# A change to a kernel

A Trainium2 kernel in raw Bass. Each change is traced through the code before it is run; then its result is given, and at the end why.

## The inputs

From the reference program:

~~~python
kernel_name = 'mk_xattn_seq_d4_seqx_r4_c736e4'
~~~

The reference program's inputs, by name, type and shape:

~~~text
x: float32 [8, 512, 256]
ctx_1024: float32 [8, 512, 256]
mask_SxS_fc0: float32 [512, 512]
L0_xattn_ln1_g: float32 [256]
L0_xattn_ln1_b: float32 [256]
L0_xattn_attn_qkv_w: float32 [768, 256]
L0_xattn_attn_qkv_b: float32 [768]
L0_xattn_attn_proj_w: float32 [256, 256]
L0_xattn_attn_proj_b: float32 [256]
L0_xattn_ln2_g: float32 [256]
L0_xattn_ln2_b: float32 [256]
L0_xattn_q_w: float32 [256, 256]
L0_xattn_q_b: float32 [256]
L0_xattn_k_w: float32 [256, 256]
L0_xattn_k_b: float32 [256]
L0_xattn_v_w: float32 [256, 256]
L0_xattn_v_b: float32 [256]
L0_xattn_ca_proj_w: float32 [256, 256]
L0_xattn_ca_proj_b: float32 [256]
L0_xattn_ln3_g: float32 [256]
L0_xattn_ln3_b: float32 [256]
L0_xattn_fc_w: float32 [1024, 256]
L0_xattn_fc_b: float32 [1024]
L0_xattn_proj_w: float32 [256, 1024]
L0_xattn_proj_b: float32 [256]
L1_xattn_Wq: float32 [256, 256]
L1_xattn_bq: float32 [256]
L1_xattn_Wk: float32 [256, 256]
L1_xattn_bk: float32 [256]
L1_xattn_Wv: float32 [256, 256]
L1_xattn_bv: float32 [256]
L1_xattn_Wo: float32 [256, 256]
L1_xattn_bo: float32 [256]
L1_xattn_ln_gamma: float32 [256]
L1_xattn_ln_beta: float32 [256]
L2_xattn_attn_ln_w: float32 [256]
L2_xattn_attn_ln_b: float32 [256]
L2_xattn_q_w: float32 [256, 256]
L2_xattn_q_b: float32 [256]
L2_xattn_k_w: float32 [256, 256]
L2_xattn_v_w: float32 [256, 256]
L2_xattn_v_b: float32 [256]
L2_xattn_o_w: float32 [256, 256]
L2_xattn_o_b: float32 [256]
L2_xattn_cross_ln_w: float32 [256]
L2_xattn_cross_ln_b: float32 [256]
L2_xattn_cq_w: float32 [256, 256]
L2_xattn_cq_b: float32 [256]
L2_xattn_ck_w: float32 [256, 256]
L2_xattn_cv_w: float32 [256, 256]
L2_xattn_cv_b: float32 [256]
L2_xattn_co_w: float32 [256, 256]
L2_xattn_co_b: float32 [256]
L2_xattn_mlp_ln_w: float32 [256]
L2_xattn_mlp_ln_b: float32 [256]
L2_xattn_fc1_w: float32 [1024, 256]
L2_xattn_fc1_b: float32 [1024]
L2_xattn_fc2_w: float32 [256, 1024]
L2_xattn_fc2_b: float32 [256]
L3_xattn_ln_g: float32 [256]
L3_xattn_ln_b: float32 [256]
L3_xattn_wq: float32 [256, 1024]
L3_xattn_bq: float32 [1024]
L3_xattn_wkv: float32 [256, 2048]
L3_xattn_bkv: float32 [2048]
L3_xattn_wo: float32 [1024, 256]
L3_xattn_bo: float32 [256]
~~~

## The kernel

This version passes the check below. Parts that the changes do not touch are left out, as marked.

~~~python
from contextlib import ExitStack
import numpy as np
import concourse.bass as bass
from concourse import mybir
F32 = mybir.dt.float32
F32R = mybir.dt.float32r
BF16 = mybir.dt.bfloat16
ALU = mybir.AluOpType
ACT = mybir.ActivationFunctionType
AX = mybir.AxisListType
P = 128
NB = 8
S = 512
E = 256
NT = S // P
NC = E // P
H = 16
HD = E // H
HS = 64
F = 4 * E
NF = F // P
EPS = 1e-5
NEG = -1e30
SELF0, CROSS0, MLP0, CROSS1, SELF2, CROSS2, MLP2, SELF3 = range(8)
ATTN = {SELF0: (False, True, False), CROSS0: (True, False, False), CROSS1: (True, False, False),
        SELF2: (False, False, True), CROSS2: (True, False, False)}
ATTN_NO = {s: n for n, s in enumerate(ATTN)}
CROSS_NO = {CROSS0: 0, CROSS1: 1, CROSS2: 2}
MLP_NO = {MLP0: 0, MLP2: 1}
UNITS = 2 * NB
G = 4
ROWS = 3 * HD + 2
R3 = H // 4
UNITS3 = R3 * NB
C_G, C_B = 0, 16
C_Q, C_K = 32, 42
C_Q3, C_K3 = 52, 60
C_V, C_F = 68, 76
N_COLS = 92
R_V, R_O = 0, 5
N_ROWS = 13
C_ID, C_MQ, C_MK = 0, P, 2 * P
BASE = 1
WCOLS = 4096
def program(nc, x_in, ctx_in, ctx_rows_in, masks_in, shapes_in, cols_in, rows_in, wts, out):
    es = ExitStack()
    with es:
        def sb(name, shape, dt=F32):
            return es.enter_context(nc.sbuf_tensor(name, shape, dt))
        def pb(name):
            return es.enter_context(nc.psum_tensor(name, [P, 512], F32))
        def sem(name):
            return es.enter_context(nc.semaphore(name))
        X = sb("X", [P, NB * NT, E])
        W = [sb("W_even", [P, WCOLS]), sb("W_odd", [P, WCOLS])]
        stk = sb("stk", [P, 32, S], F32R)
        misc = sb("misc", [P, 8, 512])
        V = sb("V", [P, 2, NT * H * 32])
        Pr = sb("Pr", [P, 2, G, S])
# ... lines 60 to 66 stand in the diff
        cols = sb("cols", [P, N_COLS])
        brow = sb("brow", [P, 2, 2, E])
        ident = sb("ident", [P, P])
        shpb = sb("shpb", [P, 3 * P], BF16)
        st6 = sb("st6", [P, NT, 6])
        mv = sb("mv", [P, NT, 2])
# ... lines 73 to 81 left out
        AT3 = misc
# ... lines 83 to 85 left out
        V3 = Vf[:, 0:v3_n].rearrange("p (a t h c) -> p a t h c", a=2, t=NT, h=G)
        cT = Vf[:, v3_n:v3_n + NC * S].rearrange("p (c n) -> p c n", c=NC)
        ones3 = Vf[:, v3_n + NC * S:v3_n + NC * S + HS]
        h1T = V[:, :, :].rearrange("p a (b n) -> p (a b) n", n=S)
        ones = XH[:, 0, 0:P]
        shp = XH[:, 0:2, :].rearrange("p a n -> p (a n)")[:, 0:3 * P]
# ... lines 92 to 97 stand in the diff
        LA = pb("LA")
        LB = pb("LB")
        LBt = LB[:, :].rearrange("p (t n) -> p t n", t=2)
        LAt = LA[:, :].rearrange("p (t n) -> p t n", t=2)
        FR = [MX[0], MX[1], ST[0], ST[1]]
        x_loaded, consts_in = sem("x_loaded"), sem("consts_in")
        w_in = [sem(f"w_in{s}") for s in range(8)]
        w3_late = sem("w3_late")
        masks_loaded = sem("masks_loaded")
        ctx_rows_loaded = sem("ctx_rows_loaded")
        ctx_in_sem = [sem("ctx_even"), sem("ctx_odd")]
        brow_in = [sem("brow_even"), sem("brow_odd")]
        shapes_done, pool_ready = sem("shapes_done"), sem("pool_ready")
        quant = sem("quant")
# ... lines 112 to 119 stand in the diff
        mrow_in = [sem("mrow_in0"), sem("mrow_in1")]
# ... lines 121 to 139 stand in the diff
        pool_init, ones_set = sem("pool_init"), sem("ones_set")
        def wait(eng, s, v):
# ... lines 142 to 147 stand in the diff
                eng.wait_ge(pool_ready, 1)
            for s, v in pairs:
                wait(eng, s, v)
        def brow_count(s):
# ... lines 152 to 168 left out
        J_T, J_K, J_Q, J_V, JOBS = 0, (2, 6), (3, 7), 4, 8
# ... lines 170 to 183 left out
        def job3(v, r, b, name, n=0):
            first = isinstance(v, int) and v == -2
            at = dict(v=0, tc=0 if first else 2, tx=2 if first else 4, kq=(0 if first else 2) + (4 if r == 2 else 0))[name]
            return jobs3(v, r, b) + at + n
        def norm3(b, which):
            return NB * SELF3 + 2 * b + which
        block = es.enter_context(nc.Block())
        @block.sync
        def _(sp):
# ... lines 193 to 210 left out
            def attention(s):
                cross, causal, addmask = ATTN[s]
                n = ATTN_NO[s]
                def slot(u, c, b, p, on):
                    half, U, GB = c % 2, UNITS * n + u, NB * n + b
                    if cross and half == 0 and on["op"] and on["a"]:
                        sp.wait_ge(la_full, JOBS * (GB - 1) + J_K[1] + 1)
# ... lines 218 to 224 stand in the diff
                            max_rows(U, half, 1)
                    if on["b"]:
                        move(U, half, 0, GB)
# ... lines 228 to 243 stand in the diff
                    sp.dma_start(stk[lo_p:lo_p + 2, G * g:G * g + G, :].bitcast(F32),
                                 mrows[32 * g:32 * g + 2 * G, :]).then_inc(mrow_in[g], 16)
                def move(U, half, g, GBu):
                    waits(sp, (ov_evac, 2 * U + g + 1),
                          (at_ready, BASE + U - 1),
# ... lines 249 to 257 left out
            def layer3(s):
                for part in (2, 3):
                    sp.dma_start(W[0][:, 2048 * (part - 2):2048 * (part - 1)],
                                 wts[s][:, 2048 * part:2048 * part + 2048]).then_inc(w3_late, 16)
                def load_ctx_rows(b):
                    sp.dma_start(XH[:, :, :], ctx_rows_in[:, bass.ds(NT * b, NT), :]).then_inc(ctx_rows_loaded, 16)
                def slot(v, r, b, on):
                    par = r % 2
                    if r == 1 and on["ln"]:
# ... lines 267 to 279 stand in the diff
                        sp.dma_start(stk[HS:HS + 2, at:at + G, :].bitcast(F32),
                                     mrows[32 * (1 - par):32 * (1 - par) + 2 * G, :]).then_inc(mrow3_in, 16)
                    if on["op"] and r == 0:
                        store(b - 1)
                def store(b):
                    sp.wait_ge(x_done, NB * s + b + 1)
# ... lines 286 to 306 left out
        def _(pe):
            def mm(o, l, r, start=True, stop=True):
                return nc.tensor.matmul(o, l, r, start=start, stop=stop)
# ... lines 310 to 313 left out
            def turn_tiles(c, bank):
                for t in range(NT):
                    last = nc.tensor.transpose(bank[:, P * t:P * t + P], XH[:, t, P * c:P * c + P], ident[:, :])
                return last
            def attention(s):
# ... lines 319 to 321 left out
                def slot(u, c, b, p, on):
                    half, par = c % 2, c // 2
                    U, GB = UNITS * n + u, NB * n + b
                    b1, GB1 = b + 1, NB * n + b + 1
# ... lines 326 to 332 stand in the diff
                            if on["m"]:
                                max_tile(U + 1, 1 - half, i, j)
                            if on["b"]:
                                score_tile(U, half, i, j)
# ... lines 337 to 413 left out
                def project_out(GBo, j, turned):
                    pe.wait_ge(at_ready, BASE + 2 * (GBo + 1))
                    wait(pe, mt_evac, turned)
                    wait(pe, op_evac, BASE + 2 * GBo + j)
                    for t in range(2):
                        tok = slice(P * (2 * j + t), P * (2 * j + t) + P)
                        for k in range(2):
                            last = mm(LBt[:, t, :], raw[:, k, tok], wo_[:, k, :], k == 0, k == 1)
                    last.then_inc(op_full, 1)
                run_slots(pe, slot)
            def mlp(s):
# ... lines 425 to 432 left out
                def batch(b, more):
# ... lines 434 to 443 left out
                    for j in range(2):
                        wait(pe, pr_evac, 2 * (MB - 1) + j + 1)
                        for t in range(2):
                            tok = slice(P * (2 * j + t), P * (2 * j + t) + P)
                            for f in range(NF):
                                last = mm(OV[j][:, E * t:E * t + E], h1T[:, f, tok], wp[:, f, :], f == 0, f == NF - 1)
# ... lines 450 to 454 left out
                batch(NB - 1, False)
            def layer3(s):
                w_q = W[1][:, 0:2048].rearrange("p (c o) -> p c o", c=NC)
                w_k = W[1][:, 2048:4096].rearrange("p (c o) -> p c o", c=NC)
                w_v = W[0][:, 0:2048].rearrange("p (c o) -> p c o", c=NC)
# ... lines 460 to 475 stand in the diff
                                max_tile(v + 1, 1 - par, h, qt)
                            if on["b"]:
                                score_tile(v, par, i, kt)
                        if on["b"] and i > 0:
                            values(v, par, i - 1)
                        elif on["tail"] and i == 0:
                            values(v - 1, 1 - par, 3)
                        if i == 0 and on["v"]:
                            for j in range(2):
                                la(job3(v, r, b, "v", j))
                                for t in range(2):
                                    tok = slice(P * (2 * j + t), P * (2 * j + t) + P)
                                    rv = (r + 1) % R3
                                    for c in range(NC):
                                        last = mm(LAt[:, t, :], cT[:, c, tok], w_v[:, c, E * rv:E * rv + E], c == 0, c == NC - 1)
# ... lines 491 to 499 stand in the diff
                            bl = 2 * ((r + 2) % R3) + i - 2
                            for kind, w in ((0, w_k), (1, w_q)):
                                la(job3(v, r, b, "kq", 2 * (i - 2) + kind))
                                source = (cT, hT)[kind]
# ... lines 504 to 509 stand in the diff
                        wait(pe, op3_evac, BASE + 2 * b)
                        for t in range(NT):
                            last = nc.tensor.transpose(LB[0:2 * G, P * t:P * t + P],
                                                       mhl[:, 1 - par, 0, t, :].bitcast(F32), ident[:, :])
                        last.then_inc(mt3_full, 1)
# ... lines 515 to 521 left out
                def max_tile(v, par, h, qt):
                    at, k_n = 16 * v + 4 * h + qt, P * (qt + 1)
                    wait(pe, mx3_red, at - 1)
                    bank, q = MX[qt % 2], 16 * par
# ... lines 526 to 529 left out
                def score_tile(v, par, h, kt):
                    at, q0 = 16 * v + 4 * h + kt, P * kt
                    wait(pe, ex3_done, at - 1)
                    bank, q = ST[kt % 2], 16 * par
                    tok = slice(P * kt, P * kt + P)
                    mm(bank[:, q0:S], stk[:, q + 8 + h, tok], stk[:, q + h, q0:S], True, False)
# ... lines 536 to 547 stand in the diff
                    turned = v + 1 if not isinstance(v, int) or v < UNITS3 else UNITS3
                    pe.wait_ge(mt3_evac, turned)
                    wait(pe, op3_evac, BASE + 2 * b + j)
                    for t in range(2):
                        tok = slice(P * (2 * j + t), P * (2 * j + t) + P)
                        for k in range(8):
                            last = mm(LBt[:, t, :], AT3[:, k, tok], w_o[:, k, :], k == 0, k == 7)
                    last.then_inc(op3_full, 1)
                run_slots3(pe, slot)
            pe.wait_ge(shapes_done, 1)
            pe.wait_ge(pool_ready, 1)
# ... lines 559 to 564 stand in the diff
                        pe.wait_ge(ones_set, 1)
                        mm(LA[:, 0:4], ones, qabs[:, :]).then_inc(quant_pe, 1)
                        pe.wait_ge(quant, QUANT_STEPS)
                    pe.wait_ge(v_ones, 2 if s >= CROSS1 else 1)
                    attention(s)
                elif s in MLP_NO:
                    mlp(s)
                else:
                    layer3(s)
        @block.scalar
        def _(act):
# ... lines 576 to 578 left out
            def attention(s):
                cross, causal, addmask = ATTN[s]
                n = ATTN_NO[s]
                def slot(u, c, b, p, on):
                    half, U, GB1 = c % 2, UNITS * n + u, NB * n + b + 1
                    for i in range(8):
# ... lines 585 to 589 left out
                        if on["a"]:
                            if half == 0 and i in (2, 3):
                                act.wait_ge(la_full, JOBS * GB1 + J_T + i - 1)
                                nc.scalar.activation(hT[:, i - 2, :], LA[:, :], ACT.Identity,
                                                     **scale_shift(s, i - 2)).then_inc(la_free, 1)
                            if i in (4, 5):
# ... lines 596 to 605 stand in the diff
                    at, q0 = 32 * U + 4 * i + h, P * (i % 4) if causal else 0
                    if h == 0:
                        wait(act, pv_done, 8 * U + i - 1)
# ... lines 609 to 618 left out
            def mlp(s):
# ... lines 620 to 624 left out
                def batch(b, more):
                    for f in range(NF):
                        at = C_F + NF * m + f
                        act.wait_ge(fc_full, NF * (NB * m + b) + f + 1)
                        nc.scalar.activation(h1T[:, f, :], FR[f % 4][:, :], ACT.Gelu,
                                             bias=cols[:, at:at + 1]).then_inc(gelu_done, 1)
# ... lines 631 to 637 left out
            def layer3(s):
                def slot(v, r, b, on):
                    par = r % 2
                    for i in range(4):
                        if on["b"]:
                            for kt in range(NT):
                                at = 16 * v + 4 * i + kt
                                if kt == 0:
                                    wait(act, pv3_done, 4 * v + i - 1)
# ... lines 647 to 652 stand in the diff
                                    act.wait_ge(la3_full, job3(v, r, b, name, c) + 1)
                                    if name == "tc" and c == 0 and on["v"]:
                                        act.wait_ge(la3_free, job3(v, r, b, "v", 2))
                                    nc.scalar.activation(to[:, c, :], LA[:, :], ACT.Identity,
                                                         **scale_shift(s, c)).then_inc(la3_free, 1)
                        if i in (2, 3) and on["a"]:
# ... lines 659 to 673 stand in the diff
                wait(act, x_done, NB * s)
                if s in ATTN:
                    attention(s)
                elif s in MLP_NO:
# ... lines 678 to 681 left out
        def _(dve):
            def layer_norm(N, tile):
                at = NT * N
                wait(dve, ln_mv, at)
                for t in range(NT):
                    nc.vector.bn_stats(st6[:, t, :], tile(t)).then_inc(ln_stats, 1)
                waits(dve, (xh_ready, N), apart=True)
                for t in range(NT):
                    waits(dve, (ln_stats, at + t + 1), apart=True)
                    nc.vector.bn_aggr(mv[:, t, :], st6[:, t, :]).then_inc(ln_mv, 1)
            def layer_norm_x(N, b):
                layer_norm(N, lambda t: xt(b, t))
            def add_to_x(b, j, bank, done):
                nc.vector.tensor_tensor(xt(b, 2 * j, 2), bank, xt(b, 2 * j, 2), ALU.add).then_inc(done, 1)
            def attention(s):
                cross, causal, addmask = ATTN[s]
                n = ATTN_NO[s]
                def slot(u, c, b, p, on):
                    half, par = c % 2, c // 2
                    U, GB = UNITS * n + u, NB * n + b
                    for i in range(8):
                        if half == 0 and i == 7 and on["a"]:
                            values_out(GB + 1, 1 - par, 0)
                        if on["m"] and i % 4 == 0:
                            wait(dve, max_split, 2 * (U + 1) - 3 + i // 4)
                        for j in range(4):
                            if on["m"]:
# ... lines 709 to 722 stand in the diff
                            dve.wait_ge(op_full, BASE + 2 * (GB - 1) + i - 3)
                            add_to_x(b - 1, i - 4, LBt, op_evac)
                        if half == 0 and i == 7 and on["a"]:
                            values_out(GB + 1, 1 - par, 1)
                def max_tile(U, half, i, qt):
                    at = 32 * U + 4 * i + qt
                    waits(dve, (mx_full, at + 1), apart=addmask)
                    bank, m = MX[qt % 2], mx[:, half, i // 4, qt, i % 4:i % 4 + 1]
                    if addmask:
                        nc.vector.tensor_tensor_reduce(bank[:, :], bank[:, :], mask_q[:, qt, :], 1.0, -3.0e38,
                                                       ALU.add, ALU.max, m).then_inc(mx_red, 1)
                    else:
                        k_n = P * (qt + 1) if causal else S
                        nc.vector.tensor_reduce(m, bank[:, 0:k_n], AX.X, ALU.max).then_inc(mx_red, 1)
                def add_mask(u, U, i, h):
                    at = 32 * U + 4 * i + h
# ... lines 739 to 744 stand in the diff
                    nc.vector.tensor_copy(ovs[:, g, :], OV[g][:, :]).then_inc(ov_evac, 1)
                def values_out(GBj, vpar, j):
                    dve.wait_ge(la_full, JOBS * GBj + J_V + j + 1)
                    to = Vh[:, vpar, 2 * j:2 * j + 2, :, :].rearrange("p t h (d two) -> p t h d two", two=2)[:, :, :, :, 0]
                    bias = brow[:, s % 2, 0:1, :].rearrange("p t (h d) -> p t h d", h=H).broadcast_to([P, 2, H, HD])
                    nc.vector.tensor_tensor(to, LAt[:, :, :].rearrange("p t (h d) -> p t h d", h=H), bias, ALU.add).then_inc(la_free, 1)
                run_slots(dve, slot)
            def mlp(s):
                m = MLP_NO[s]
                def batch(b, more):
                    if more:
                        layer_norm_x(NB * s + b + 1, b + 1)
                    for j in range(2):
                        dve.wait_ge(pr_full, 2 * (NB * m + b) + j + 1)
                        add_to_x(b, j, OV[j][:, :].rearrange("p (t n) -> p t n", t=2), pr_evac)
                layer_norm_x(NB * s, 0)
                batch(0, True)
# ... lines 762 to 767 stand in the diff
                gam, thr, neg = qst[:, 0:4], qst[:, 4:8], qst[:, 8:12]
                wm = w[:, 0:2048].rearrange("p (m n) -> p m n", m=4)
                dve.wait_ge(w_in[CROSS1], 16)
                nc.vector.tensor_reduce(qabs[:, :], wm, AX.X, ALU.add, apply_absolute_value=True).then_inc(quant, 4)
# ... lines 772 to 789 left out
            def layer3(s):
                def slot(v, r, b, on):
                    par = r % 2
                    for i in range(4):
                        if on["m"]:
                            if i == 0:
                                wait(dve, max3_split, v)
                            for h in M_HEADS[i]:
                                for qt in range(NT):
# ... lines 799 to 804 stand in the diff
                            for j in range(2):
# ... lines 806 to 838 stand in the diff
            dve.wait_ge(consts_in, 48)
            for n, done in enumerate((op_full, op_evac, op3_evac, at_ready)):
                nc.vector.memset(qst[:, n:n + 1], 0.0).then_inc(done, BASE)
# ... lines 842 to 844 left out
            for s in range(8):
                wait(dve, x_done, NB * s)
                dve.wait_ge(brow_in[s % 2], brow_count(s))
# ... lines 848 to 859 stand in the diff
            def layer_norm(N, rows, turned=None, turned_at=0):
                waits(pool, (ln_mv, NT * (N + 1)),
                      (xh_ready, N), apart=True)
                nc.gpsimd.tensor_scalar(rstd[:, 0, :], mv[:, :, 1], EPS, None, ALU.add).then_inc(ln_pool, 1)
                pool.wait_ge(ln_pool, 3 * N + 1)
                nc.gpsimd.tensor_tensor(rstd[:, 1, :], rstd[:, 0, :], mhalf[:, :], ALU.pow).then_inc(ln_pool, 1)
                pool.wait_ge(ln_pool, 3 * N + 2)
                if turned is not None:
                    wait(pool, turned, turned_at)
                nc.gpsimd.tensor_tensor(XH[:, :, :], rows, mv[:, :, 0:1].broadcast_to([P, NT, E]),
                                        ALU.subtract).then_inc(ln_pool, 1)
                pool.wait_ge(ln_pool, 3 * N + 3)
                nc.gpsimd.tensor_tensor(XH[:, :, :], XH[:, :, :], rstd[:, 1, :].rearrange("p (t a) -> p t a", a=1).broadcast_to([P, NT, E]),
                                        ALU.mult).then_inc(xh_ready, 1)
# ... lines 874 to 884 stand in the diff
                nc.gpsimd.tensor_tensor(mhl[:, half, g, :, G:2 * G], mx[:, half, g, :, :],
                                        mhl[:, half, g, :, 0:G].bitcast(F32), ALU.subtract).then_inc(lo_sem, 1)
            def attention(s):
                n = ATTN_NO[s]
                def slot(u, c, b, p, on):
                    half = c % 2
                    U, GB = UNITS * n + u, NB * n + b
                    if on["b"]:
                        maxima(U, half, 1)
# ... lines 894 to 918 stand in the diff
                    split_max(half, g, max_hi, max_split, 2 * U + g)
                run_slots(pool, slot)
            def mlp(s):
                m = MLP_NO[s]
# ... lines 923 to 932 left out
            def layer3(s):
                def slot(v, r, b, on):
                    par = r % 2
# ... lines 936 to 973 stand in the diff
                nc.gpsimd.memset(ones_at, 1.0).then_inc(v_ones, 1)
            nc.gpsimd.memset(mhalf[:, :], -0.5).then_inc(pool_init, 1)
            for half in range(2):
                lo_p = 64 * half + 32
# ... lines 978 to 1026 left out
    weights, cols, rows = [None] * 8, np.zeros((P, N_COLS), np.float32), np.zeros((N_ROWS, E), np.float32)
# ... lines 1028 to 1078 left out
~~~

## The check

Each version is built for the chip and then run in the instruction-level simulator with its race detector on. The run must end, and the outputs must be finite and agree with the reference within bounds. A version can fail by a data race, a semaphore race, a deadlock, NaN or inf, wrong values, a read of memory that it has not written, or a refusal by the build. The simulator fills memory that was never written with NaN and refuses most reads of bytes that still belong to an earlier tile.

## Change 1, to the kernel above

~~~diff
--- before.py
+++ after.py
@@ -60,7 +60,6 @@
         sums = sb("sums", [P, 2, S])
         XH = sb("XH", [P, NT, E])
         hT = sb("hT", [P, NC, S])
-        qk32 = sb("qk32", [P, S])
         hi = sb("hi", [P, 2, S], F32R)
         lo = sb("lo", [P, 2, S], F32R)
         mrows = sb("mrows", [P, S])
@@ -92,6 +91,7 @@
         identb = shpb[:, C_ID:C_ID + P]
         mask_q = W[0][:, 2048:4096].rearrange("p (t n) -> p t n", t=NT)
         mask_k = W[1][:, 2048:4096].rearrange("p (t n) -> p t n", t=NT)
+        columns3 = Pr[:, 0, 0:2, :].rearrange("p a (k m) -> p (a k) m", m=P)
         MX = [pb("MX0"), pb("MX1")]
         ST = [pb("ST0"), pb("ST1")]
         OV = [pb("OV0"), pb("OV1")]
@@ -112,8 +112,8 @@
         quant_pe = sem("quant_pe")
         ln_stats, ln_mv, ln_pool, xh_ready = sem("ln_stats"), sem("ln_mv"), sem("ln_pool"), sem("xh_ready")
         la_full, la_free = sem("la_full"), sem("la_free")
-        split_hi, split_done = sem("split_hi"), sem("split_done")
-        stack_in = [sem("stack_in0"), sem("stack_in1")]
+        hi_done, wq_scaled = sem("hi_done"), sem("wq_scaled")
+        stack_in = [[sem(f"stack_in{g}_{kind}") for kind in "kq"] for g in range(2)]
         mx_full, mx_red = sem("mx_full"), sem("mx_red")
         max_hi, max_split = sem("max_hi"), sem("max_split")
         mt_full, mt_evac = sem("mt_full"), sem("mt_evac")
@@ -121,19 +121,20 @@
         st_full, st_masked, ex_done = sem("st_full"), sem("st_masked"), sem("ex_done")
         pv_done, ov_evac = sem("pv_done"), sem("ov_evac")
         ov_moved = [sem("ov_moved0"), sem("ov_moved1")]
-        recip_done, at_mul, at_ready = sem("recip_done"), sem("at_mul"), sem("at_ready")
+        recip_done, at_ready = sem("recip_done"), sem("at_ready")
         op_full, op_evac, x_done = sem("op_full"), sem("op_evac"), sem("x_done")
         v_ones = sem("v_ones")
         fc_full, gelu_done, pr_full, pr_evac, ml_full, ml_evac = (
             sem("fc_full"), sem("gelu_done"), sem("pr_full"), sem("pr_evac"), sem("ml_full"), sem("ml_evac"))
         la3_full, la3_free = sem("la3_full"), sem("la3_free")
-        split3_hi, split3_done = sem("split3_hi"), sem("split3_done")
-        stack3_in = [sem("stack3_in0"), sem("stack3_in1")]
+        hi3_done = sem("hi3_done")
+        stack3_in = [[sem(f"stack3_in{bl}_{kind}") for kind in "kq"] for bl in range(2)]
         mx3_full, mx3_red = sem("mx3_full"), sem("mx3_red")
         max3_hi, max3_split = sem("max3_hi"), sem("max3_split")
         mt3_full, mt3_evac, mrow3_in = sem("mt3_full"), sem("mt3_evac"), sem("mrow3_in")
         st3_full, ex3_done, pv3_done = sem("st3_full"), sem("ex3_done"), sem("pv3_done")
-        rc3_done, nm3_done, at3_ready = sem("rc3_done"), sem("nm3_done"), sem("at3_ready")
+        ov3_evac, rc3_done, at3_ready = sem("ov3_evac"), sem("rc3_done"), sem("at3_ready")
+        bias3 = sem("bias3")
         op3_full, op3_evac = sem("op3_full"), sem("op3_evac")
         stack3_ones = sem("stack3_ones")
         stored = sem("stored")
@@ -142,6 +143,7 @@
             if not isinstance(v, int) or v > 0:
                 eng.wait_ge(s, v)
         QUANT_STEPS = 18
+        SCALED = {s: n + 1 for n, s in enumerate([*ATTN, SELF3])}
         def waits(eng, *pairs, apart=False):
             pairs = [(s, v if isinstance(v, int) else eng.to_reg(v)) for s, v in pairs]
             if apart and any(not isinstance(v, int) for _, v in pairs):
@@ -218,7 +220,7 @@
                         load_ctx(b + 1, 1 - c // 2)
                     for g in range(2):
                         if g == 1 and on["a"] is not None and on["stack1"]:
-                            stack(U + 1, 1 - half, 1)
+                            stack(U + 1, 1 - half, 1, GB + half)
                         if g == 0 and on["tail"]:
                             move(U - 1, 1 - half, 1, GB - 1 + half)
                         if g == 0 and on["b"]:
@@ -228,16 +230,17 @@
                     if on["m"]:
                         max_rows(U + 1, 1 - half, 0)
                     if on["a"]:
-                        stack(U + 2, half, 0)
-                def stack(U, half, g):
-                    wait(sp, st_full, 32 * (U - 2) + 16 * (g + 1))
+                        stack(U + 2, half, 0, GB + 1)
+                def stack(U, half, g, GBj):
+                    free = (st_full, 32 * (U - 2) + 16 * (g + 1))
                     for kind, parts in ((0, (hi, lo, hi)), (1, (hi, hi, lo))):
-                        sp.wait_ge(split_done, 2 * U + kind + 1)
+                        parts_in = (la_free, JOBS * GBj + (J_K, J_Q)[kind][half] + 1)
+                        waits(sp, *([free, parts_in] if kind == 0 else [parts_in]))
                         at = (8 if kind == 0 else 0) + G * g
                         for r, part in enumerate(parts):
                             lo_p = 64 * half + HD * r
                             sp.dma_start(stk[lo_p:lo_p + HD, at:at + G, :].bitcast(F32),
-                                         part[64 * g:64 * g + 64, kind, :].bitcast(F32)).then_inc(stack_in[g], 16)
+                                         part[64 * g:64 * g + 64, kind, :].bitcast(F32)).then_inc(stack_in[g][kind], 16)
                 def max_rows(U, half, g):
                     sp.wait_ge(mt_evac, 2 * U + g + 1)
                     lo_p = 64 * half + 3 * HD
@@ -267,13 +270,14 @@
                         load_ctx_rows(b + 1)
                     if on["a"]:
                         for bl in range(2):
-                            wait(sp, st3_full, 16 * v + 8 * (bl + 1))
+                            free = (st3_full, 16 * v + 8 * (bl + 1))
                             for kind, parts in ((0, (hi, hi, lo)), (1, (hi, lo, hi))):
-                                sp.wait_ge(split3_done, 2 * (2 * (v + 2) + bl) + kind + 1)
+                                parts_in = (la3_free, job3(v, r, b, "kq", 2 * bl + kind) + 1)
+                                waits(sp, *([free, parts_in] if kind == 0 else [parts_in]))
                                 for n, (part, lo_p, form) in enumerate(zip(parts, (0, 64, 0), (0, 0, 1))):
                                     at = 16 * par + 8 * (1 - kind) + 4 * form + 2 * bl
                                     sp.dma_start(stk[lo_p:lo_p + HS, at:at + 2, :].bitcast(F32),
-                                                 part[:, kind, :].bitcast(F32)).then_inc(stack3_in[bl], 16)
+                                                 part[:, kind, :].bitcast(F32)).then_inc(stack3_in[bl][kind], 16)
                     if on["m"]:
                         sp.wait_ge(mt3_evac, v + 2)
                         at = 16 * (1 - par) + 4
@@ -326,7 +330,8 @@
                     for i in range(8):
                         g = i // 4
                         if on["m"] and i % 4 == 0:
-                            pe.wait_ge(stack_in[g], 96 * (U + 2))
+                            for kind in range(2):
+                                pe.wait_ge(stack_in[g][kind], 48 * (U + 2))
                         if on["b"] and i % 4 == 0:
                             pe.wait_ge(mrow_in[g], 16 * (U + 1))
                         for j in range(4):
@@ -460,16 +465,23 @@
                 w_o = W[0][:, 2048:4096].rearrange("p (k o) -> p k o", k=8)
                 pe.wait_ge(w3_late, 32)
                 pe.wait_ge(stack3_ones, 3)
+                pe.wait_ge(bias3, 1)
+                for k in range(8):
+                    last = mm(LB[:, 0:E], columns3[:, k, :], w_o[:, k, :], k == 0, k == 7)
+                last.then_inc(bias3, 1)
+                pe.wait_ge(bias3, 3)
                 def slot(v, r, b, on):
                     par = r % 2
                     for i in range(4):
                         if i == 0:
                             if on["m"]:
-                                pe.wait_ge(stack3_in[0], 96 * (v + 2))
+                                for kind in range(2):
+                                    pe.wait_ge(stack3_in[0][kind], 48 * (v + 2))
                             if on["b"]:
                                 pe.wait_ge(mrow3_in, 16 * (v + 1))
                         if i == 1 and on["m"]:
-                            pe.wait_ge(stack3_in[1], 96 * (v + 2))
+                            for kind in range(2):
+                                pe.wait_ge(stack3_in[1][kind], 48 * (v + 2))
                         tiles = [(h, qt) for h in M_HEADS[i] for qt in range(NT)] if on["m"] else []
                         for kt in range(NT):
                             for h, qt in tiles[len(tiles) * kt // 4:len(tiles) * (kt + 1) // 4]:
@@ -491,9 +503,8 @@
                                 last.then_inc(la3_full, 1)
                         if i == 0 and r == 2 and on["a"]:
                             turn_batch(v, r, b, "tc", norm3(b + 1, 0))
-                        if i == 1 and r == 0 and on["op"]:
-                            for j in range(2):
-                                project_out(b - 1, j, v)
+                        if i == 2 and r == 0 and on["op"]:
+                            project_out(b - 1, 0, v)
                         if i == 2 and r == 2 and on["a"]:
                             turn_batch(v, r, b, "tx", norm3(b + 1, 1))
                         if i in (2, 3) and on["a"]:
@@ -504,6 +515,8 @@
                                 for c in range(NC):
                                     last = mm(LA[:, :], w[:, c, P * bl:P * bl + P], source[:, c, :], c == 0, c == NC - 1)
                                 last.then_inc(la3_full, 1)
+                        if i == 2 and r == 0 and on["op"]:
+                            project_out(b - 1, 1, v)
                     if on["m"]:
                         pe.wait_ge(max3_split, v + 2)
                         wait(pe, mt3_evac, v + 1)
@@ -536,12 +549,13 @@
                     mm(bank[:, q0:S], stk[0:HS + 2, q + 12 + h, tok], stk[0:HS + 2, q + 4 + h, q0:S], False, False)
                     mm(bank[:, q0:q0 + P], identb, shpb[:, C_MK:C_MK + P], False, True).then_inc(st3_full, 1)
                 def values(v, par, i):
-                    at = 4 * v + i
-                    wait(pe, nm3_done, at - 1)
+                    if i % 2 == 0:
+                        wait(pe, ov3_evac, 4 * v + i)
+                    lo_p = HS * (i % 2)
                     for kt in range(NT):
-                        pe.wait_ge(ex3_done, 4 * at + kt + 1)
-                        for lo_p, w in ((0, V3[:, par, kt, i, :]), (HS, ones3)):
-                            last = mm(OV[i % 2][lo_p:lo_p + HS, P * kt:S], w, Pr[:, i % 2, kt, P * kt:S], kt == 0, kt == NT - 1)
+                        pe.wait_ge(ex3_done, 16 * v + 4 * i + kt + 1)
+                        for bank, w in ((OV[0], V3[:, par, kt, i, :]), (OV[1], ones3)):
+                            last = mm(bank[lo_p:lo_p + HS, P * kt:S], w, Pr[:, i % 2, kt, P * kt:S], kt == 0, kt == NT - 1)
                     last.then_inc(pv3_done, 1)
                 def project_out(b, j, v):
                     pe.wait_ge(at3_ready, 8 * (b + 1))
@@ -559,6 +573,8 @@
             for s in range(8):
                 wait(pe, x_done, NB * s)
                 pe.wait_ge(w_in[s], 16)
+                if s not in MLP_NO:
+                    pe.wait_ge(wq_scaled, SCALED[s])
                 if s in ATTN:
                     if s == CROSS1:
                         pe.wait_ge(quant, 4)
@@ -596,10 +612,11 @@
                                 kind = i - 4
                                 k = (J_K, J_Q)[kind][half]
                                 act.wait_ge(la_full, JOBS * GB1 + k + 1)
-                                wait(act, split_done, 2 * (U + 2) + kind)
+                                for g in range(2):
+                                    wait(act, stack_in[g][kind], 48 * (U + 2))
                                 at = (C_K, C_Q)[kind] + 2 * n + half
-                                nc.scalar.activation(qk32[:, :], LA[:, :], ACT.Identity, bias=cols[:, at:at + 1],
-                                                     scale=1.0 if kind == 0 else HD ** -0.5).then_inc(la_free, 1)
+                                nc.scalar.activation(hi[:, kind, :], LA[:, :], ACT.Identity,
+                                                     bias=cols[:, at:at + 1]).then_inc(hi_done, 1)
                         if i == 5 and on["m"]:
                             rows_out(U + 1, 0)
                 def exp_tile(u, U, i, h):
@@ -647,6 +664,12 @@
                                 act.wait_ge(st3_full, at + 1)
                                 nc.scalar.activation(Pr[:, i % 2, kt, P * kt:S], ST[kt % 2][:, P * kt:S],
                                                      ACT.Exp).then_inc(ex3_done, 1)
+                                if kt == 0 and i == 3:
+                                    pair_out(v, r, b, 0)
+                                if kt == 0 and i == 1 and on["tail"]:
+                                    pair_out(v - 1, (r - 1) % R3, b, 1)
+                        elif i == 1 and on["tail"]:
+                            pair_out(v - 1, (r - 1) % R3, b, 1)
                         for at_i, name, to in ((0, "tc", cT), (2, "tx", hT)):
                             if i == at_i and r == 2 and on["a"]:
                                 for c in range(NC):
@@ -659,15 +682,23 @@
                             bl = 2 * ((r + 2) % R3) + i - 2
                             for kind in range(2):
                                 act.wait_ge(la3_full, job3(v, r, b, "kq", 2 * (i - 2) + kind) + 1)
-                                wait(act, split3_done, 2 * (2 * (v + 2) + i - 2) + kind)
+                                before = 48 * (v + 2 + i - 2)
+                                wait(act, stack3_in[3 - i][kind], before)
                                 at = (C_K3, C_Q3)[kind] + bl
-                                nc.scalar.activation(qk32[:, :], LA[:, :], ACT.Identity, bias=cols[:, at:at + 1],
-                                                     scale=1.0 if kind == 0 else HS ** -0.5).then_inc(la3_free, 1)
+                                nc.scalar.activation(hi[:, kind, :], LA[:, :], ACT.Identity,
+                                                     bias=cols[:, at:at + 1]).then_inc(hi3_done, 1)
                     if on["m"]:
                         act.wait_ge(mt3_full, v + 2)
                         wait(act, mrow3_in, 16 * (v + 1))
                         lo_p = 32 * (1 - par)
                         nc.scalar.activation(mrows[lo_p:lo_p + 2 * G, :], LB[0:2 * G, :], ACT.Copy).then_inc(mt3_evac, 1)
+                def pair_out(v, r, b, j):
+                    act.wait_ge(pv3_done, 4 * v + 2 * j + 2)
+                    if r == 0 and j == 0:
+                        wait(act, op3_full, 2 * b)
+                    nc.scalar.activation(AT3[:, 2 * r + j, :], OV[0][:, :], ACT.Copy).then_inc(ov3_evac, 1)
+                    wait(act, at3_ready, 2 * v + j - 1)
+                    nc.scalar.activation(sums[:, j, :], OV[1][:, :], ACT.Copy).then_inc(ov3_evac, 1)
                 run_slots3(act, slot)
             act.wait_ge(pool_ready, 1)
             for s in range(8):
@@ -709,14 +740,14 @@
                                 max_tile(U + 1, 1 - half, i, j)
                             if on["b"] and addmask:
                                 add_mask(u, U, i, j)
+                            if i == 2 and on["tail"]:
+                                invert(U, 1 - half, j)
+                            if i in (5, 6) and j == 0 and on["a"]:
+                                low_part(U, half, i - 5)
                         if i == 0 and half == 0 and on["a"]:
                             layer_norm_x(NB * s + b + 1, b + 1)
                         if i == 1 and on["tail"]:
                             product_out(U - 1, 1)
-                        if i == 2 and on["tail"]:
-                            dve.wait_ge(ov_moved[0], 32 * U)
-                            dve.wait_ge(ov_moved[1], 32 * U)
-                            nc.vector.reciprocal(sums[:, 1 - half, :], sums[:, 1 - half, :]).then_inc(recip_done, 1)
                         if i == 5 and on["b"]:
                             product_out(U, 0)
                         if half == 0 and on["op"] and i in (4, 5):
@@ -739,6 +770,17 @@
                     dve.wait_ge(st_full, at + 1)
                     nc.vector.tensor_tensor(ST[h % 2][:, :], ST[h % 2][:, :], mask_k[:, i % 4, :],
                                             ALU.add).then_inc(st_masked, 1)
+                def invert(U, half, j):
+                    if j == 0:
+                        dve.wait_ge(ov_moved[0], 32 * U)
+                        dve.wait_ge(ov_moved[1], 32 * U)
+                    part = sums[:, half, P * j:P * j + P]
+                    nc.vector.reciprocal(part, part).then_inc(recip_done, 1)
+                def low_part(U, half, kind):
+                    dve.wait_ge(hi_done, 2 * (U + 2) + kind + 1)
+                    at = (C_K, C_Q)[kind] + 2 * n + half
+                    nc.vector.scalar_tensor_tensor(lo[:, kind, :], LA[:, :], cols[:, at:at + 1], hi[:, kind, :].bitcast(F32),
+                                                   ALU.add, ALU.subtract).then_inc(la_free, 1)
                 def product_out(U, g):
                     dve.wait_ge(pv_done, 8 * U + 4 * (g + 1))
                     wait(dve, ov_moved[g], 32 * U)
@@ -762,6 +804,9 @@
                 with dve.Fori(1, NB - 1) as b:
                     batch(b, True)
                 batch(NB - 1, False)
+            def scale_queries(s, w, width):
+                dve.wait_ge(w_in[s], 16)
+                nc.vector.tensor_scalar(w, w, width ** -0.5, None, ALU.mult).then_inc(wq_scaled, 1)
             def quantize():
                 w = W[CROSS1 % 2]
                 up, down = Pr[:, 0, :, :], Pr[:, 1, :, :]
@@ -799,6 +844,11 @@
                                     dve.wait_ge(mx3_full, 16 * (v + 1) + 4 * h + qt + 1)
                                     nc.vector.tensor_reduce(mx[:, 1 - par, 0, qt, h:h + 1], MX[qt % 2][:, 0:P * (qt + 1)],
                                                             AX.X, ALU.max).then_inc(mx3_red, 1)
+                                    if i == 1 and on["tail"]:
+                                        invert(v - 1, 1, P * qt, P)
+                        elif i == 1 and on["tail"]:
+                            for qt in range(NT):
+                                invert(v - 1, 1, P * qt, P)
                         if i == 0 and on["v"]:
                             if on["tail"]:
                                 dve.wait_ge(pv3_done, 4 * v)
@@ -806,33 +856,42 @@
                                 dve.wait_ge(la3_full, job3(v, r, b, "v", j) + 1)
                                 nc.vector.tensor_copy(V3[:, 1 - par, 2 * j:2 * j + 2, :, :],
                                                       LAt[:, :, :].rearrange("p t (h d) -> p t h d", h=G)).then_inc(la3_free, 1)
-                        if i == 1 and r == 0 and on["op"]:
-                            for j in range(2):
-                                dve.wait_ge(op3_full, 2 * (b - 1) + j + 1)
-                                add_to_x(b - 1, j, LBt, op3_evac)
-                        if on["b"] and i > 0:
-                            normalize(v, r, b, i - 1)
-                        elif on["tail"] and i == 0:
-                            normalize(v - 1, (r - 1) % R3, None, 3)
+                        if i == 3 and on["b"]:
+                            invert(v, 0, 0, S)
+                        if i == 2 and r == 0 and on["op"]:
+                            add_out(b - 1, 0)
+                        if i in (2, 3) and on["a"]:
+                            for kind in range(2):
+                                low_part(v, r, i - 2, kind)
+                        if i == 2 and r == 0 and on["op"]:
+                            add_out(b - 1, 1)
                         if i == 2 and r == 1 and on["ln"]:
                             norm_ctx(b + 1)
                         if i == 0 and r == 2 and on["a"] and on["b"]:
                             norm_x(b + 1)
-                def normalize(v, r, b, i):
-                    at = 4 * v + i
-                    dve.wait_ge(pv3_done, at + 1)
-                    nc.vector.reciprocal(sums[0:HS, i % 2, :], OV[i % 2][HS:P, :]).then_inc(rc3_done, 1)
-                    if r == 0 and i == 0:
-                        wait(dve, op3_full, 2 * b)
-                    dve.wait_ge(rc3_done, at + 1)
-                    lo_p = HS * (i % 2)
-                    nc.vector.tensor_tensor(AT3[lo_p:lo_p + HS, 2 * r + i // 2, :], OV[i % 2][0:HS, :],
-                                            sums[0:HS, i % 2, :], ALU.mult).then_inc(nm3_done, 1)
+                def invert(v, j, at, n):
+                    if at == 0:
+                        dve.wait_ge(ov3_evac, 4 * v + 2 * j + 2)
+                    part = sums[:, j, at:at + n]
+                    nc.vector.reciprocal(part, part).then_inc(rc3_done, 4 * n // S)
+                def add_out(b, j):
+                    dve.wait_ge(op3_full, 2 * b + j + 1)
+                    add_to_x(b, j, LBt, op3_evac)
+                def low_part(v, r, bl, kind):
+                    dve.wait_ge(hi3_done, 2 * (2 * (v + 2) + bl) + kind + 1)
+                    at = (C_K3, C_Q3)[kind] + 2 * ((r + 2) % R3) + bl
+                    nc.vector.scalar_tensor_tensor(lo[:, kind, :], LA[:, :], cols[:, at:at + 1], hi[:, kind, :].bitcast(F32),
+                                                   ALU.add, ALU.subtract).then_inc(la3_free, 1)
                 def norm_ctx(b):
                     dve.wait_ge(ctx_rows_loaded, 16 * (b + 1))
                     layer_norm(norm3(b, 0), lambda t: XH[:, t, :])
                 def norm_x(b):
                     layer_norm_x(norm3(b, 1), b)
+                nc.vector.tensor_copy(columns3, cols[:, C_V:C_V + 8].rearrange("p (k a) -> p k a", a=1).broadcast_to([P, 8, P])
+                                      ).then_inc(bias3, 1)
+                dve.wait_ge(bias3, 2)
+                row = brow[:, SELF3 % 2, 1, :]
+                nc.vector.tensor_tensor(row, LB[:, 0:E], row, ALU.add).then_inc(bias3, 1)
                 norm_ctx(0)
                 norm_x(0)
                 run_slots3(dve, slot)
@@ -848,12 +907,15 @@
                 if s in ATTN:
                     if s == CROSS1:
                         quantize()
+                        dve.wait_ge(quant, QUANT_STEPS)
+                    scale_queries(s, W[s % 2][:, 0:512], HD)
                     if addmask_of(s):
                         dve.wait_ge(masks_loaded, 32)
                     attention(s)
                 elif s in MLP_NO:
                     mlp(s)
                 else:
+                    scale_queries(s, W[s % 2][:, 0:2048], HS)
                     layer3(s)
         @block.gpsimd
         def _(pool):
@@ -874,11 +936,6 @@
             def add_bias(s, b):
                 bias = brow[:, s % 2, 1:2, :].broadcast_to([P, NT, E])
                 nc.gpsimd.tensor_tensor(xt(b, 0, NT), xt(b, 0, NT), bias, ALU.add).then_inc(x_done, 1)
-            def split(kind, hi_sem, lo_sem, at):
-                nc.gpsimd.tensor_copy(hi[:, kind, :], qk32[:, :]).then_inc(hi_sem, 1)
-                pool.wait_ge(hi_sem, at + 1)
-                nc.gpsimd.tensor_tensor(lo[:, kind, :], qk32[:, :], hi[:, kind, :].bitcast(F32),
-                                        ALU.subtract).then_inc(lo_sem, 1)
             def split_max(half, g, hi_sem, lo_sem, at):
                 nc.gpsimd.tensor_copy(mhl[:, half, g, :, 0:G], mx[:, half, g, :, :]).then_inc(hi_sem, 1)
                 pool.wait_ge(hi_sem, at + 1)
@@ -894,25 +951,14 @@
                     if half == 0 and on["a"]:
                         layer_norm(NB * s + b + 1, xt(b + 1, 0, NT), la_full, JOBS * GB + 2)
                     if on["tail"]:
-                        pool.wait_ge(recip_done, U)
+                        pool.wait_ge(recip_done, 4 * U)
                         nc.gpsimd.tensor_tensor(raw[:, 1 - half, :], raw[:, 1 - half, :], sums[:, 1 - half, :],
                                                 ALU.mult).then_inc(at_ready, 1)
-                    if on["a"]:
-                        key_query(U, half, b, 0)
                     if on["m"]:
                         maxima(U + 1, 1 - half, 0)
-                    if on["a"]:
-                        key_query(U, half, b, 1)
                     if half == 0 and on["op"]:
                         pool.wait_ge(op_evac, BASE + 2 * GB)
                         add_bias(s, b - 1)
-                def key_query(U, half, b, kind):
-                    done = (la_free, JOBS * (NB * n + b + 1) + (J_K, J_Q)[kind][half] + 1)
-                    if kind == 0:
-                        waits(pool, done, (stack_in[0], 96 * (U + 2)), (stack_in[1], 96 * (U + 2)), apart=True)
-                    else:
-                        waits(pool, done, apart=True)
-                    split(kind, split_hi, split_done, 2 * (U + 2) + kind)
                 def maxima(U, half, g):
                     waits(pool, (mx_red, 32 * U + 16 * (g + 1)),
                           (mt_full, 2 * (U - 2) + g + 1), apart=True)
@@ -936,38 +982,29 @@
                     if r == 2 and on["a"]:
                         layer_norm(norm3(b + 1, 1), xt(b + 1, 0, NT), la3_full, job3(v, r, b, "tc", 1) + 1)
                     if on["tail"]:
-                        value_bias(v - 1, (r - 1) % R3, 1)
+                        normalize(v - 1, (r - 1) % R3, 1)
+                    if r == 1 and on["ln"]:
+                        layer_norm(norm3(b + 1, 0), XH[:, :, :])
+                    if on["m"]:
+                        waits(pool, (mx3_red, 16 * (v + 2)),
+                              (mt3_full, v), apart=True)
+                        split_max(1 - par, 0, max3_hi, max3_split, v + 1)
                     if r == 0 and on["op"]:
                         pool.wait_ge(op3_evac, BASE + 2 * b)
                         add_bias(s, b - 1)
                     if on["b"]:
-                        value_bias(v, r, 0)
-                    if r == 1 and on["ln"]:
-                        layer_norm(norm3(b + 1, 0), XH[:, :, :])
-                    for bl in range(2):
-                        if on["a"]:
-                            for kind in range(2):
-                                done = (la3_free, job3(v, r, b, "kq", 2 * bl + kind) + 1)
-                                if kind == 0:
-                                    waits(pool, done, (stack3_in[1 - bl], 96 * (v + 2 + bl)), apart=True)
-                                else:
-                                    waits(pool, done, apart=True)
-                                split(kind, split3_hi, split3_done, 2 * (2 * (v + 2) + bl) + kind)
-                        if bl == 0 and on["m"]:
-                            waits(pool, (mx3_red, 16 * (v + 2)),
-                                  (mt3_full, v), apart=True)
-                            split_max(1 - par, 0, max3_hi, max3_split, v + 1)
-                def value_bias(v, r, j):
-                    waits(pool, (nm3_done, 4 * v + 2 * (j + 1)), apart=True)
-                    blk = 2 * r + j
-                    nc.gpsimd.tensor_scalar(AT3[:, blk, :], AT3[:, blk, :], cols[:, C_V + blk:C_V + blk + 1], None,
-                                            ALU.add).then_inc(at3_ready, 1)
+                        normalize(v, r, 0)
+                def normalize(v, r, j):
+                    pool.wait_ge(rc3_done, 8 * v + 4 * (j + 1))
+                    pair = AT3[:, 2 * r + j, :]
+                    nc.gpsimd.tensor_tensor(pair, pair, sums[:, j, :], ALU.mult).then_inc(at3_ready, 1)
                 nc.gpsimd.memset(ones3, 1.0).then_inc(stack3_ones, 1)
                 for par in range(2):
                     pool.wait_ge(stack3_ones, par + 1)
                     nc.gpsimd.memset(stk[HS:P, 16 * par + 12:16 * par + 16, :].bitcast(F32), -1.0).then_inc(stack3_ones, 1)
                 pool.wait_ge(stack3_ones, 3)
                 layer_norm(norm3(0, 0), XH[:, :, :])
+                pool.wait_ge(bias3, 3)
                 run_slots3(pool, slot)
             def columns_of_one():
                 ones_at = Vh[:, :, :, :, :].rearrange("p a t h (d two) -> p (a t h) d two", two=2)[:, :, :, 1]
~~~

### Trace

1. Hunks in order.
- Buffers: `qk32` is removed. `columns3` is a view of `Pr[:, 0, 0:2, :]`, shape [P, 8, 128].
- Semaphores: `hi_done` and `wq_scaled` replace `split_hi` and `split_done`; `hi3_done` likewise. `stack_in` and `stack3_in` split by kind. `at_mul` and `nm3_done` go; `ov3_evac` and `bias3` come.
- `SCALED` maps SELF0, CROSS0, CROSS1, SELF2, CROSS2, SELF3 to 1..6.
- sync: `stack` takes `GBj` and waits on `la_free`; layer 3 waits on `la3_free`.
- tensor: per-kind stack waits, the bias fold through LB, projection moved to i == 2, values in OV[0] and ones in OV[1], and a wait on `wq_scaled` at the head of each non-MLP stage.
- scalar: writes `hi` directly; `pair_out` evacuates OV[0] and OV[1].
- vector: `low_part`, split reciprocals, `scale_queries`, a `quant` wait, bias fold, `add_out`.
- gpsimd: splits removed; `normalize` multiplies AT3 by `sums`.

2. Does `stack` wait for the right LA job? In slot U the scalar engine makes unit U+2 from batch GB+1, and `stack(U + 2, half, 0, GB + 1)` agrees. Group 1 is `stack(U + 1, 1 - half, 1, GB + half)`: for half 0, U+1 is the second unit of GB; for half 1, it is the first of GB+1. Both agree. The count for K at half 0 is 8*GBj + 2 + 1, one past job 2.

3. Can `hi` or `lo` be overwritten while a DMA reads it? Each kind of each group issues three DMAs, 48 per unit. For U = -2 the wait is 0; for U = -1 it is 48, unit 0 stacked; for U = 5 it is 336, units 0 to 6. The scalar engine waits on both groups through `wait(act, stack_in[g][kind], 48 * (U + 2))`. The vector write of `lo` follows `hi_done` at 2*(U+2)+kind+1, which follows that wait. Each semaphore now holds the DMAs of one group and kind, and the full sum is awaited. No overwrite.

4. Who frees LA? `hi` reads LA first, then `low_part` reads it and increments `la_free` once. The job keeps one increment, and the matmul behind it cannot start before both reads. The two engines are kept apart by `hi_done`, so there is no bank collision. `scalar_tensor_tensor` has LA as its only PSUM tensor, with `hi` and the [P, 1] column in SBUF; that is legal. All start in partition 0, so no quadrant differs.

5. Does the later free block the tensor engine? K is freed at vector i = 5 after `max_tile(U + 1, 1 - half, 5, 0)`. The attention LA jobs are in left-out lines, so their place is not visible; nothing printed shows a cycle there.

6. Is the scale right? Before, the query was LA * 0.25 + bias; now Wq is scaled by 16 ** -0.5 = 0.25 and the same bias is added. That is the same value and exact in binary. The column range 0:512 is one [2 x 256] matrix; whether it holds Wq in the attention stages is in left-out lines. Layer 3 prints `w_q = W[1][:, 0:2048]`, and SELF3 % 2 is 1, so that range matches.

7. Where is the scale ordered against its reader? Tensor side, in order, for each stage:
`wait(pe, x_done, NB * s)`, `pe.wait_ge(w_in[s], 16)`, `pe.wait_ge(wq_scaled, SCALED[s])`, and only then the CROSS1 block with `pe.wait_ge(quant, 4)` and `mm(LA[:, 0:4], ones, qabs[:, :]).then_inc(quant_pe, 1)`.
Vector side: `quantize()`, `dve.wait_ge(quant, QUANT_STEPS)`, `scale_queries(...)`.
- SELF0, first trip: vector increments to 1, tensor waits for 1. Passes.
- CROSS0: 2 against 2. Passes.
- MLP0: no wait.
- CROSS1 (s = 3): tensor waits for `wq_scaled` 3 while it stands at 2.

8. Can the vector engine reach the third increment without the tensor engine? `quantize` starts with the `tensor_reduce` of `wm` into `qabs`, which adds 4 to `quant`. The remaining steps up to 18 turn the sum over partitions into thresholds and quantize the weights with them. That sum exists only as the result of `mm(LA[:, 0:4], ones, qabs)`, announced by `quant_pe`. The line that waits on `quant_pe` is among the left-out ones, but the semaphore has no other visible purpose, and the thresholds in `qst` need the LA result. So `quant` stays short of 18, the third `wq_scaled` increment never comes, and the `mm` stands behind the wait for it in the tensor engine's own stream. Before the change the tensor engine went straight from `w_in` to `quant` 4, so the circle is new.

9. Could another instruction raise `wq_scaled`? Only `scale_queries` has `.then_inc(wq_scaled, 1)`, called once per attention stage and once for SELF3, each in the vector engine's program order. Nothing before CROSS1 adds a third. The circle is closed on every schedule.

10. Are earlier stages clean? `invert` splits the reciprocal into four pieces of 128 columns; each adds 1, and gpsimd waits for 4*U: unit 0 gives 4 at U = 1. The pieces are disjoint and in place. `ov_moved` is awaited at j == 0. No fault appears ahead of CROSS1.

11. Layer 3, briefly. `ov3_evac` gains 2 per pair, 4 per v. `values` waits 4v at i = 0 and 4v + 2 at i = 2, while `invert` waits 4v + 2j + 2. `rc3_done` gains 4 by one full reciprocal or four quarters, 8 per v, matching `8 * v + 4 * (j + 1)`. `bias3` runs 1 (columns), 2 (matmul), 3 (row), each awaited by the next. The value bias goes through w_o because each attention row sums to one after normalizing. Sound, though never reached.

12. Weighing: steps 7 to 9 give a circular wait at stage CROSS1, met whatever the timing; the only unprinted link is the vector-side wait on `quant_pe`. The earlier stages show nothing that would fail first. The forecast is that SELF0, CROSS0 and MLP0 finish, and then the tensor engine waits on `wq_scaled` and the vector engine on the tensor engine's sum for ever.

Verdict before the run: it deadlocks (chance of passing: 4 in 100).

### Result

The version deadlocked.

~~~text
DeadlockException: Deadlock detected!
simulate(): machine quiescent with 19 timeline(s) still parked — deadlock:
  core 0 I-19406: parked on SemWait { wait: SyncWait { sync_type: semaphore, id: 125, ant_name: Some("la_full"), wait_mode: sem_ge_imm, wait_value: Some(129), wait_reg: None }, receive_overhead_ns: 8 }
  core 0 I-26334: parked on SemWait { wait: SyncWait { sync_type: semaphore, id: 120, ant_name: Some("quant_pe"), wait_mode: sem_ge_imm, wait_value: Some(1), wait_reg: None }, receive_overhead_ns: 7 }
[cut]
~~~

## Trying a fix

Steps 7 to 9 found it: the tensor engine's wait for `wq_scaled` 3 stands before the `mm` that raises `quant_pe`. I-26334 is parked on `quant_pe` 1. I-19406, on `la_full` 129, matches the scalar engine at CROSS1, 8 * 16 + 1, with no new LA job.

~~~diff
--- before.py
+++ after.py
@@ -574,12 +574,12 @@
                 wait(pe, x_done, NB * s)
                 pe.wait_ge(w_in[s], 16)
+                if s == CROSS1:
+                    pe.wait_ge(quant, 4)
+                    pe.wait_ge(ones_set, 1)
+                    mm(LA[:, 0:4], ones, qabs[:, :]).then_inc(quant_pe, 1)
+                    pe.wait_ge(quant, QUANT_STEPS)
                 if s not in MLP_NO:
                     pe.wait_ge(wq_scaled, SCALED[s])
                 if s in ATTN:
-                    if s == CROSS1:
-                        pe.wait_ge(quant, 4)
-                        pe.wait_ge(ones_set, 1)
-                        mm(LA[:, 0:4], ones, qabs[:, :]).then_inc(quant_pe, 1)
-                        pe.wait_ge(quant, QUANT_STEPS)
                     pe.wait_ge(v_ones, 2 if s >= CROSS1 else 1)
                     attention(s)
~~~

The tensor engine now issues the sum before it waits for `wq_scaled`, so `quant` can reach 18 and `scale_queries` can make the third increment. Every projection still follows its stage's wait, and the sum reads only `ones` and `qabs`, not the scaled weights. No count changes. The remaining risk is a fault in the rest of CROSS1, SELF2, CROSS2, MLP2 or layer 3, which the failing run never reached; the printed counts of layer 3 agree, so a pass is likely. Chance of passing: 82 in 100.

The patched version passed the check.

The run confirms the circle and its cure in the simulator; the patched version was not run on a chip. The patch only moves the CROSS1 block ahead of the `wq_scaled` wait, so it adds no order and gives up nothing of the change. No other printed place needed mending to pass this check. SELF2, CROSS2 and layer 3 now run and pass with the rest, but no run tested one of their hunks alone.

## Why change 1 failed

The rule comes from the code and the message: a wait must not stand on its own queue ahead of the instruction that leads to its increment. Before the change the scale was an operand of the scalar engine's activation, so the tensor engine had no weight scaling to await. A chip would hang too: the Trainium skill's page "Debugging Trainium Hangs" names an unsatisfiable set of semaphore waits as a cause (not run).

The trace in hindsight. The forecast was right, by the true cause; steps 7 to 9 decided it, and they hold. Step 8 rested on a left-out line for the wait on `quant_pe`; the message shows that such a wait exists. The printed part of the message does not show the tensor engine's own wait; that it stands at `wq_scaled` follows from the printed order, and the patch bears it out. Step 10's forecast that nothing fails before CROSS1 is borne out by the place of the stop. Steps 5 and 6 left open the place of the attention LA jobs and the Wq columns. The failing run did not reach layer 3, but the patched version carries these parts unchanged and passes, which settles them for the simulator.

To carry over. When a wait is added at the head of a stage loop, check each stage for an instruction of this queue that the awaited increment depends on, directly or through other engines, and whether it comes after the new wait.
